# Latent attention, rotary attention with mixture of experts, attention, gated feed-forward

A Trainium2 kernel in raw Bass, and a series of changes to it. Each change is traced through the code, then its result is given.

The kernel runs five stages in turn, `A`, `SB`, `M_`, `SC` and `F_`, and each compute engine steps through a stage with a loop over the B = 4 batch elements. Activations stay in SBUF between stages, and the eight PSUM banks are three `work` banks, three score banks and two value banks. The Tensor engine does the matmuls, the Scalar engine the exponentials and copies, the Vector engine the elementwise work, GpSimd the inverse roots, and the sync engine the DMAs, including the restacking of the bf16 `piece` buffers through DRAM. Order between engines comes from semaphores: a `Tally` turns trip `b` and a position `k` into the count `b * self.per + (self.start + k)`, and `Work` hands its banks out in name order with one ready count for all of them and one free count per bank. Inside the Vector engine, `Steps` raises a step count after an instruction and waits for it at once.

## The inputs

The reference program's inputs, by name, type and shape:

~~~text
L0_attn_x: float32 [4, 512, 128]
L0_attn_w_kv_down: float32 [128, 128]
L0_attn_w_kv_up: float32 [128, 2048]
L0_attn_w_q: float32 [128, 1024]
L0_attn_w_out: float32 [1024, 128]
L0_ffn_ln1_g: float32 [128]
L0_ffn_ln1_b: float32 [128]
L0_ffn_Wqkv: float32 [128, 384]
L0_ffn_Wproj: float32 [128, 128]
L0_ffn_ln2_g: float32 [128]
L0_ffn_ln2_b: float32 [128]
L0_ffn_Wgate: float32 [128, 8]
L0_ffn_W1: float32 [8, 128, 512]
L0_ffn_b1: float32 [8, 512]
L0_ffn_W2: float32 [8, 512, 128]
L0_ffn_b2: float32 [8, 128]
L1_attn_Wq: float32 [128, 128]
L1_attn_Wk: float32 [128, 128]
L1_attn_Wv: float32 [128, 128]
L1_attn_Wo: float32 [128, 128]
L1_attn_bo: float32 [128]
L1_ffn_w_gate: int32 [384, 128]
L1_ffn_w_up: int32 [384, 128]
L1_ffn_w_down: int32 [128, 384]
~~~

## The kernel

This version passes the check below. Parts that the changes do not touch are left out, as marked.

~~~python
from contextlib import ExitStack
import numpy as np
import concourse.bass as bass
from concourse import mybir
F32 = mybir.dt.float32
BF16 = mybir.dt.bfloat16
I32 = mybir.dt.int32
ALU = mybir.AluOpType
ACT = mybir.ActivationFunctionType
AX_X = mybir.AxisListType.X
P = 128
B, T, C = 4, 512, 128
TILES = T // P
HEADS = 16
HD_A = 64
HD_S = C // HEADS
PIECES = 3
STACK = PIECES * PIECES * HD_S
EXPERTS, FFN, CAP = 8, 512, 512
FT = FFN // P
HID = 384
HT = HID // P
EPS = 1e-5
GROUP = 4
PAIR_TILES = 5
ST_TILES = HEADS // 2 * PAIR_TILES
GROUP_TILES = GROUP // 2 * PAIR_TILES
AHEAD = 13
CONSTS = 9
LAG = 2
P_RING = 5
ST_BANKS = 3
PV_BANKS = 2
WORK_BANKS = 3
def pair_tile(n):
    a, k = 2 * (n // PAIR_TILES), n % PAIR_TILES
    return [
        [(a, 0, 0, 512)],
        [(a, 1, 0, 384), (a, 3, 384, 128)],
        [(a + 1, 0, 0, 512)],
        [(a, 2, 0, 256), (a + 1, 2, 256, 256)],
        [(a + 1, 1, 0, 384), (a + 1, 3, 384, 128)],
    ][k]
def max_tile(m):
    a, k = 2 * (m // PAIR_TILES), m % PAIR_TILES
    return [
        [(a, 3, 0, 512)],
        [(a, 2, 0, 384), (a, 0, 384, 128)],
        [(a + 1, 3, 0, 512)],
        [(a, 1, 0, 256), (a + 1, 1, 256, 256)],
        [(a + 1, 2, 0, 384), (a + 1, 0, 384, 128)],
    ][k]
class Tally:
    def __init__(self, sem, per, start=0):
        self.sem, self.per, self.start = sem, per, start
    def at(self, b, k):
        return b * self.per + (self.start + k)
class Work:
    def __init__(self, names, ready, free):
        self.names = names
        self.ready = Tally(ready, len(names))
        uses = [len(range(k, len(names), WORK_BANKS)) for k in range(WORK_BANKS)]
        self.free = [Tally(s, u, 1) for s, u in zip(free, uses)]
        self.index = {name: n for n, name in enumerate(names)}
    def bank(self, name):
        return self.index[name] % WORK_BANKS
    def wait_free(self, eng, b, name):
        n = self.index[name]
        t = self.free[n % WORK_BANKS]
        eng.wait_ge(t.sem, t.at(b, n // WORK_BANKS))
    def wait_copied(self, eng, b, name):
        n = self.index[name]
        t = self.free[n % WORK_BANKS]
        eng.wait_ge(t.sem, t.at(b, n // WORK_BANKS + 1))
    def wait_ready(self, eng, b, name):
        eng.wait_ge(self.ready.sem, self.ready.at(b, self.index[name] + 1))
def attention_tail():
    names = []
    for n in range(ST_TILES + LAG):
        if n + AHEAD < ST_TILES:
            names.append(f"max{n + AHEAD}")
        if n % GROUP_TILES == GROUP_TILES - 2 and n // GROUP_TILES + 1 < HEADS // GROUP:
            names.append(f"turn{n // GROUP_TILES + 1}")
    return names + ["out"]
def attention_head():
    return [f"max{m}" for m in range(GROUP_TILES)] + [f"max{m}" for m in range(GROUP_TILES, AHEAD)] + ["turn0"]
def program(nc, x, w_down, w_upv, w_qT, w_kT, w_out, ln1g, ln1b, b_wq, b_wqr, b_wk, b_wkr, b_wv, b_wo,
            ln2g, ln2b, w_gate, w1, b1, w2, b2, c_wq, c_wk, c_wv, c_wo, c_bo, f_gate, f_up, f_down,
            identf_d, identb_d, mask_d, maskT_d, cos_d, sin_d, sel_d, tri_d, order_d, out):
    with ExitStack() as ctx:
        def sb(name, shape, dt=F32):
            return ctx.enter_context(nc.sbuf_tensor(name, shape, dt))
        def sem(name):
            return ctx.enter_context(nc.semaphore(name))
        work = [ctx.enter_context(nc.psum_tensor(f"work{k}", [P, 512], F32)) for k in range(WORK_BANKS)]
        st = [ctx.enter_context(nc.psum_tensor(f"scores{k}", [P, 512], F32)) for k in range(ST_BANKS)]
        pv = [ctx.enter_context(nc.psum_tensor(f"values{k}", [P, 512], F32)) for k in range(PV_BANKS)]
        X = sb("X", [P, B * TILES, C])
        U = sb("U", [P, B * TILES, C])
        H = sb("H", [P, TILES, C])
# ... lines 101 to 111 left out
        QP = sb("QP", [P, HEADS, T])
        QK = QP[:, :, :].bitcast(BF16).rearrange("p h (s t) -> p s h t", s=2)
        QS, KS = QK[:, 0], QK[:, 1]
        V = sb("V", [P, TILES * 2 * 1152])
        VA = V[:, 0:TILES * HEADS * P].rearrange("p (i h c) -> p i h c", i=TILES, h=HEADS)
        VS = V[:, :].rearrange("p (i s c) -> p i s c", i=TILES, s=2)
        PT = sb("PT", [P, P_RING, 512])
        MX = sb("MX", [P, 2, TILES, GROUP])
        MR = sb("MR", [P, TILES, GROUP])
        MS = sb("MS", [P, TILES, P], BF16)
        MT = sb("MT", [P, 2, T], BF16)
# ... lines 123 to 136 left out
        M = early[:, 0:HEADS * P].rearrange("p (h c) -> p h c", h=HEADS)
# ... lines 138 to 165 left out
        keep = sb("keep", [P, TILES, EXPERTS])
        ge = sb("ge", [P, TILES, EXPERTS])
        geT = sb("geT", [EXPERTS, TILES, P])
        acc = sb("acc", [P, TILES, C])
        scratch = nc.dram_tensor("scratch", [2, PIECES, HEADS, HD_S, T], BF16).ap()
        loaded_x, loaded_a, loaded_const = sem("loaded_x"), sem("loaded_a"), sem("loaded_const")
        loaded_b, loaded_moe, loaded_f = sem("loaded_b"), sem("loaded_moe"), sem("loaded_f")
        setup = sem("setup")
        folded, fold_free = sem("folded"), sem("fold_free")
        zeroed = sem("zeroed")
        stored = sem("stored")
        ffn_weights = sem("ffn_weights")
        class Stage:
# ... lines 179 to 198 left out
        def s_names(rope):
            return (["hT"] + (["q", "qr", "k", "kr"] if rope else ["q", "k"]) + ["v"]
                    + attention_head() + attention_tail())
        m_names = ["hT", "logits", "count", "gT", "b2"] + [f"h{e}.{f}" for e in range(EXPERTS) for f in range(FT)]
        f_names = ["hT"] + [f"{w}{f}" for f in range(HT) for w in "gu"] + ["out"]
        A = Stage("a", a_names, 31, HEADS)
        SB = Stage("b", s_names(True), 29, 2, 2)
        M_ = Stage("m", m_names, 25)
        SC = Stage("c", s_names(False), 23, 2)
        F_ = Stage("f", f_names, 3)
        s_split = {"b": Tally(sem("b_pieces_ready"), 2), "c": Tally(sem("c_pieces_ready"), 2)}
        s_spilt = {"b": Tally(sem("b_pieces_in_dram"), 32), "c": Tally(sem("c_pieces_in_dram"), 32)}
        s_stack = {"b": Tally(sem("b_stacks_ready"), 16 * 18), "c": Tally(sem("c_stacks_ready"), 16 * 18)}
        m_exp = Tally(sem("m_exp_ready"), 1)
        m_masks = Tally(sem("m_masks_ready"), 1)
        m_gate = Tally(sem("m_gates_ready"), 1)
        m_out = Tally(sem("m_expert_ready"), EXPERTS)
        m_acc = Tally(sem("m_expert_added"), EXPERTS, PV_BANKS)
        stages = [A, SB, M_, SC, F_]
        def hid2(e):
            return yT[:, e % 2 * FT:(e % 2 + 1) * FT, :]
        def value_blocks(k):
            i, half = k // 2, k % 2
            dst = VA[:, i, half * 8:(half + 1) * 8, :].rearrange("p (a b) c -> p a (b c)", b=2)
            dst = dst.rearrange("p a (q c) -> p a q c", c=HD_A)[:, :, 0:4:3, :]
            src = work[A.work.bank(f"v{k}")][:, :].rearrange("p (a q c) -> p a q c", q=2, c=HD_A)
            return dst, src
        block = ctx.enter_context(nc.Block())
        @block.sync
        def _(sp):
            for s in stages:
                for t in s.work.free:
                    sp.sem_inc(t.sem, t.start)
            for s in (A, SB, SC):
                for t in (s.probs, s.pv, s.y):
                    sp.sem_inc(t.sem, t.start)
            sp.sem_inc(m_acc.sem, m_acc.start)
            sp.sem_inc(fold_free, WORK_BANKS)
            sp.dma_start(X[:, :, :], x.rearrange("(t p) c -> p t c", p=P)).then_inc(loaded_x, 16)
            for dst, src in ((identf[:, :], identf_d), (identb[:, :], identb_d), (maskb[:, :], mask_d),
                             (maskTb[:, :], maskT_d), (selb[:, :, :], sel_d), (cos[:, :], cos_d),
                             (sin[:, :], sin_d), (trib[:, :], tri_d), (order[:, :, :], order_d)):
                sp.dma_start(dst, src).then_inc(loaded_const, 16)
            for dst, src in ((WqT, w_qT.rearrange("(a p) c -> p a c", p=P)),
                             (WkT, w_kT.rearrange("(a p) c -> p a c", p=P)),
                             (Wd[:, :], w_down), (Wv[:, :], w_upv),
                             (Wo[:, :, :], w_out.rearrange("(a p) c -> p a c", p=P))):
                sp.dma_start(dst, src).then_inc(loaded_a, 16)
            for dst, src in ((BWq, b_wq), (BWqr, b_wqr), (BWk, b_wk), (BWkr, b_wkr), (BWv, b_wv), (BWo, b_wo),
                             (CWq, c_wq), (CWk, c_wk), (CWv, c_wv), (CWo, c_wo),
                             (bos[:, :, :], c_bo.to_broadcast([P, TILES, C])),
                             (ln[:, 0:1], ln1g), (ln[:, 1:2], ln1b), (ln[:, 2:3], ln2g), (ln[:, 3:4], ln2b)):
                sp.dma_start(dst, src).then_inc(loaded_b, 16)
            for dst, src in ((Wg[:, :], w_gate), (W1[:, :, :], w1.rearrange("e d f -> d e f")),
                             (b1s[:, :, :], b1.rearrange("p (e f) -> p e f", e=EXPERTS)),
                             (W2[:, :, :], w2.rearrange("(a p) c -> p a c", p=P)), (b2s[:, :], b2)):
                sp.dma_start(dst, src).then_inc(loaded_moe, 16)
            def stack_pieces(tag):
                with sp.Fori(0, B) as b:
                    for w in range(2):
                        sp.wait_ge(s_split[tag].sem, s_split[tag].at(b, w + 1))
                        sp.dma_start(scratch[w].rearrange("g h d t -> (h d) g t"), piece[:, w, :, :]
                                     ).then_inc(s_spilt[tag].sem, 16)
                        sp.wait_ge(s_spilt[tag].sem, s_spilt[tag].at(b, 16 * (w + 1)))
                        for r in range(PIECES):
                            for g in range(PIECES):
                                row = (r * PIECES + g) * HD_S
                                dst = (QS, KS)[w][row:row + HD_S, :, :]
                                src = scratch[w, (g, r)[w]].rearrange("h d t -> d h t")
                                sp.dma_start(dst, src).then_inc(s_stack[tag].sem, 16)
            stack_pieces("b")
            A.work.wait_copied(sp, B - 1, "out")
            for dst, src in ((WfI[:, 0:HID], f_gate), (WfI[:, HID:2 * HID], f_up),
                             (WfI[:, 2 * HID:3 * HID].rearrange("p (a c) -> p a c", c=C),
                              f_down.rearrange("(a p) c -> p a c", p=P))):
                sp.dma_start(dst, src).then_inc(loaded_f, 16)
            stack_pieces("c")
            with sp.Fori(0, B) as b:
                F_.work.wait_copied(sp, b, "out")
                sp.dma_start(out.rearrange("(t p) c -> p t c", p=P)[:, bass.ds(b * TILES, TILES), :],
                             X[:, bass.ds(b * TILES, TILES), :]).then_inc(stored, 16)
            sp.wait_ge(stored, 16 * B)
        @block.gpsimd
        def _(pool):
            nc.gpsimd.memset(neghalf[:, :], -0.5).then_inc(setup, 1)
            nc.gpsimd.memset(VA, 1.0).then_inc(setup, 1)
            nc.gpsimd.memset(MS[:, :, :], 0.0).then_inc(setup, 1)
            nc.gpsimd.memset(onesb[:, :], 1.0).then_inc(setup, 1)
            nc.gpsimd.memset(before[:, 0, :], 0.0).then_inc(setup, 1)
            pool.wait_ge(setup, 5)
            def inverse_root(s, b, k):
                pool.wait_ge(s.var.sem, s.var.at(b, k + 1))
                nc.gpsimd.tensor_tensor(rstd[:, :], veps[:, :], neghalf[:, :], ALU.pow).then_inc(s.rstd.sem, 1)
            with pool.Fori(0, B) as b:
                inverse_root(A, b, 0)
            A.work.wait_copied(pool, B - 1, "out")
            nc.gpsimd.memset(V[:, :], 0.0).then_inc(zeroed, 1)
            pool.wait_ge(zeroed, 1)
            for i in range(TILES):
                for s in range(2):
                    stripes = VS[:, i, s, 64 - 64 * s:64 - 64 * s + 8 * 136].rearrange("p (h c) -> p h c", c=136)
                    nc.gpsimd.memset(stripes[:, :, 0:HD_S], 1.0).then_inc(zeroed, 1)
            with pool.Fori(0, B) as b:
                inverse_root(SB, b, 0)
                inverse_root(SB, b, 1)
            for s in (M_, SC, F_):
                with pool.Fori(0, B) as b:
                    inverse_root(s, b, 0)
        @block.tensor
        def _(pe):
            def turn_h(s, b):
                pe.wait_ge(s.normed.sem, s.normed.at(b, 1))
                s.work.wait_free(pe, b, "hT")
                for i in range(TILES):
                    last = pe.transpose(work[s.work.bank("hT")][:, i * P:(i + 1) * P], H[:, i, :], identf[:, :])
                last.then_inc(s.work.ready.sem, 1)
            def product(s, b, name, lhsT, rhs):
                s.work.wait_free(pe, b, name)
                pe.matmul(work[s.work.bank(name)][:, :], lhsT, rhs, start=True, stop=True
                          ).then_inc(s.work.ready.sem, 1)
            def max_scores(s, b, m, q_of, k_of):
                name = f"max{m}"
                s.work.wait_free(pe, b, name)
                bank = work[s.work.bank(name)]
                for h, i, c, w in max_tile(m):
                    pe.matmul(bank[:, c:c + w], q_of(h, i * P, (i + 1) * P), k_of(h, 0, w), start=True, stop=False)
                    last = pe.matmul(bank[:, c + w - P:c + w], identb[:, :], maskb[:, :], start=False, stop=True)
                last.then_inc(s.work.ready.sem, 1)
            def turn_max(s, b, g):
                pe.wait_ge(s.pieces.sem, s.pieces.at(b, g + 1))
                s.work.wait_free(pe, b, f"turn{g}")
                bank = work[s.work.bank(f"turn{g}")][:, :].bitcast(BF16)
                for i in range(TILES):
                    last = pe.transpose(bank[:, i * P:(i + 1) * P], MS[:, i, :], identb[:, :])
                last.then_inc(s.work.ready.sem, 1)
            def scores(s, b, n, q_of, k_of):
                g = n // GROUP_TILES
                if n % GROUP_TILES == 0:
                    s.work.wait_copied(pe, b, f"turn{g}")
                pe.wait_ge(s.probs.sem, s.probs.at(b, max(n - ST_BANKS + 1, 0)))
                bank = st[n % ST_BANKS]
                for h, j, c, w in pair_tile(n):
# ... lines 341 to 346 left out
            def values(s, b, n, v_of, per_bank):
                pe.wait_ge(s.probs.sem, s.probs.at(b, n + 1))
                for h, j, c, w in pair_tile(n):
                    use = h // per_bank
                    first = j == 0 and h % per_bank == 0
                    if first:
                        pe.wait_ge(s.y.sem, s.y.at(b, use - PV_BANKS + 1))
                    final = h % per_bank == per_bank - 1 and (j == 2 if h % 2 == 0 else j == 3)
                    last = pe.matmul(pv[use % PV_BANKS][:, T - w:T], v_of(h, j), PT[:, n % P_RING, c:c + w],
                                     start=first, stop=final)
                last.then_inc(s.pv.sem, 1)
# ... lines 358 to 370 left out
            def output(s, b, rows):
                pe.wait_ge(s.y.sem, s.y.at(b, s.y.per))
                s.work.wait_free(pe, b, "out")
                bank = work[s.work.bank("out")]
                for i in range(TILES):
                    for k, (y, w) in enumerate(rows):
                        last = pe.matmul(bank[:, i * C:(i + 1) * C], y[:, i * P:(i + 1) * P], w,
                                         start=k == 0, stop=k == len(rows) - 1)
                last.then_inc(s.work.ready.sem, 1)
            pe.wait_ge(loaded_a, 16 * 5)
            pe.wait_ge(loaded_const, 16 * CONSTS)
            pe.wait_ge(setup, 5)
            for h in range(HEADS):
                if h >= WORK_BANKS:
                    pe.wait_ge(fold_free, h + 1)
                r = slice(64 * (h % 2), 64 * (h % 2) + 64)
                pe.matmul(work[h % WORK_BANKS][:, 0:P], WqT[r, h // 2, :], WkT[r, h // 2, :],
                          start=True, stop=True).then_inc(folded, 1)
# ... lines 389 to 406 left out
            def small_attention(s, tag, names, wv, wo):
                with pe.Fori(0, B) as b:
# ... lines 409 to 417 left out
                    s.work.wait_copied(pe, b, "v")
                    pe.wait_ge(s_stack[tag].sem, s_stack[tag].at(b, 16 * 18))
                    attention(s, b, lambda h, c0, c1: QS[0:STACK, h, c0:c1], lambda h, c0, c1: KS[0:STACK, h, c0:c1],
                              lambda h, j: VS[:, j, h // 8, h % 8 * P:(h % 8 + 1) * P], 8)
# ... lines 422 to 426 left out
            with pe.Fori(0, B) as b:
                s = M_
                turn_h(s, b)
                s.work.wait_copied(pe, b, "hT")
                s.work.wait_free(pe, b, "logits")
                for i in range(TILES):
                    last = pe.matmul(work[s.work.bank("logits")][:, i * EXPERTS:(i + 1) * EXPERTS],
                                     hT[:, i * P:(i + 1) * P], Wg[:, :], start=True, stop=True)
                last.then_inc(s.work.ready.sem, 1)
                pe.wait_ge(m_masks.sem, m_masks.at(b, 1))
                s.work.wait_free(pe, b, "count")
                bank = work[s.work.bank("count")][:, 0:TILES * EXPERTS]
                pe.matmul(bank, trib[:, :], maskb16[:, :, :].rearrange("p i e -> p (i e)"), start=True, stop=False)
                pe.matmul(bank, onesb[:, :], before16[:, :, :].rearrange("p i e -> p (i e)"), start=False, stop=True
                          ).then_inc(s.work.ready.sem, 1)
                pe.wait_ge(m_gate.sem, m_gate.at(b, 1))
                s.work.wait_free(pe, b, "gT")
                for i in range(TILES):
# ... lines 445 to 447 left out
                s.work.wait_free(pe, b, "b2")
                for i in range(TILES):
                    last = pe.matmul(work[s.work.bank("b2")][:, i * C:(i + 1) * C], geT[:, i, :], b2s[:, :],
                                     start=True, stop=True)
                last.then_inc(s.work.ready.sem, 1)
                def expert_out(e):
                    for f in range(FT):
                        s.work.wait_copied(pe, b, f"h{e}.{f}")
                    pe.wait_ge(m_acc.sem, m_acc.at(b, e - PV_BANKS + 1))
                    for i in range(TILES):
                        for f in range(FT):
                            last = pe.matmul(pv[e % PV_BANKS][:, i * C:(i + 1) * C],
                                             hid2(e)[:, f, i * P:(i + 1) * P], W2[:, e * FT + f, :],
                                             start=f == 0, stop=f == FT - 1)
                    last.then_inc(m_out.sem, 1)
# ... lines 463 to 470 left out
            with pe.Fori(0, B) as b:
                s = F_
                turn_h(s, b)
                s.work.wait_copied(pe, b, "hT")
                for f in range(HT):
                    product(s, b, f"g{f}", Wf[:, f * P:(f + 1) * P], hT[:, :])
                    product(s, b, f"u{f}", Wf[:, HID + f * P:HID + (f + 1) * P], hT[:, :])
                for f in range(HT):
                    s.work.wait_copied(pe, b, f"u{f}")
                s.work.wait_free(pe, b, "out")
                for i in range(TILES):
                    for f in range(HT):
                        last = pe.matmul(work[s.work.bank("out")][:, i * C:(i + 1) * C],
                                         hidF[:, f, i * P:(i + 1) * P],
                                         Wf[:, 2 * HID + f * C:2 * HID + (f + 1) * C], start=f == 0, stop=f == HT - 1)
                last.then_inc(s.work.ready.sem, 1)
        @block.scalar
        def _(act):
            def free(s, name):
                return s.work.free[s.work.bank(name)].sem
            def bank(s, name):
                return work[s.work.bank(name)]
            def exponentials(s, b, scale):
                for n in range(ST_TILES):
                    act.wait_ge(s.scores.sem, s.scores.at(b, n + 1))
                    act.wait_ge(s.pv.sem, s.pv.at(b, n - P_RING + 1))
                    nc.scalar.activation(PT[:, n % P_RING, :], st[n % ST_BANKS][:, :], ACT.Exp, scale=scale
                                         ).then_inc(s.probs.sem, 1)
            def copy(s, b, name, dst, src=None):
                s.work.wait_ready(act, b, name)
                nc.scalar.activation(dst, bank(s, name)[:, :] if src is None else src, ACT.Copy
                                     ).then_inc(free(s, name), 1)
            for h in range(HEADS):
                act.wait_ge(folded, h + 1)
                nc.scalar.activation(M[:, h, :], work[h % WORK_BANKS][:, 0:P], ACT.Copy).then_inc(fold_free, 1)
            act.wait_ge(setup, 5)
            with act.Fori(0, B) as b:
                copy(A, b, "hT", hT[:, :])
# ... lines 509 to 515 left out
            def small(s, rope):
                with act.Fori(0, B) as b:
                    if rope:
                        s.work.wait_ready(act, b, "hT")
                        nc.scalar.activation(hT[:, :], bank(s, "hT")[:, :], ACT.Identity, bias=ln[:, 1:2],
                                             scale=ln[:, 0:1]).then_inc(free(s, "hT"), 1)
                    else:
                        copy(s, b, "hT", hT[:, :])
                    s.work.wait_ready(act, b, "v")
                    src = bank(s, "v")[:, :].rearrange("p (i h d) -> p i h d", i=TILES, d=HD_S)
                    for half in range(2):
# ... lines 527 to 529 left out
                    exponentials(s, b, HD_S ** -0.5)
            act.wait_ge(loaded_b, 16 * 15)
            act.wait_ge(zeroed, 1 + 2 * TILES)
            small(SB, True)
            act.wait_ge(loaded_moe, 16 * 5)
            with act.Fori(0, B) as b:
                s = M_
                s.work.wait_ready(act, b, "hT")
                nc.scalar.activation(hT[:, :], bank(s, "hT")[:, :], ACT.Identity, bias=ln[:, 3:4],
                                     scale=ln[:, 2:3]).then_inc(free(s, "hT"), 1)
                s.work.wait_copied(act, b, "logits")
                nc.scalar.activation(gates[:, :, :], lg[:, :, :], ACT.Exp).then_inc(m_exp.sem, 1)
                for e in range(EXPERTS):
                    for f in range(FT):
                        s.work.wait_ready(act, b, f"h{e}.{f}")
                        nc.scalar.activation(hid2(e)[:, f, :], bank(s, f"h{e}.{f}")[:, :], ACT.Gelu,
                                             bias=b1s[:, e, f:f + 1]).then_inc(free(s, f"h{e}.{f}"), 1)
            small(SC, False)
            with act.Fori(0, B) as b:
                s = F_
                copy(s, b, "hT", hT[:, :])
                for f in range(HT):
                    s.work.wait_ready(act, b, f"g{f}")
                    nc.scalar.activation(siluF[:, f, :], bank(s, f"g{f}")[:, :], ACT.Silu
                                         ).then_inc(free(s, f"g{f}"), 1)
        @block.vector
        def _(dve):
            v = nc.vector
            class Steps:
                def __init__(self, s, b):
                    self.s, self.b, self.n = s, b, 0
                def __call__(self, ins):
                    self.n += 1
                    ins.then_inc(self.s.step.sem, 1)
                    dve.wait_ge(self.s.step.sem, self.s.step.at(self.b, self.n))
                def end(self):
                    assert self.n == self.s.step.per, (self.s.step.sem, self.n)
            def free(s, name):
                return s.work.free[s.work.bank(name)].sem
            def bank(s, name):
                return work[s.work.bank(name)]
            def layernorm(s, b, step, k, src, dst):
                for i in range(TILES):
                    last = v.bn_stats(stats[:, i, :], src[:, i, :])
# ... lines 574 to 581 left out
                v.tensor_tensor(veps[:, :], mv[:, :, 1], mean[:, :, 3], ALU.add).then_inc(s.var.sem, 1)
                dve.wait_ge(s.rstd.sem, s.rstd.at(b, k + 1))
                for i in range(TILES):
                    last = v.tensor_scalar(dst[:, i, :], src[:, i, :], mv[:, i, 0:1], rstd[:, i:i + 1],
# ... lines 586 to 600 left out
            def split_maxima(s, b, step, g):
                for m in range(GROUP_TILES * (g + 1) - 3, GROUP_TILES * (g + 1)):
                    s.work.wait_copied(dve, b, f"max{m}")
                mx = MX[:, g % 2]
                p1, p2, p3 = [MS[:, :, 32 * k:32 * k + GROUP] for k in range(PIECES)]
                step(v.tensor_copy(p1, mx))
                step(v.tensor_tensor(MR[:, :, :], mx, p1, ALU.subtract))
                step(v.tensor_copy(p2, MR[:, :, :]))
                v.tensor_tensor(p3, MR[:, :, :], p2, ALU.subtract).then_inc(s.pieces.sem, 1)
            def turned(s, b, g):
                s.work.wait_ready(dve, b, f"turn{g}")
                v.tensor_copy(MT[:, g % 2, :], bank(s, f"turn{g}")[:, :].bitcast(BF16)[:, 0:T]
                              ).then_inc(free(s, f"turn{g}"), 1)
            def normalise(s, b, step, n, use, dst):
                dve.wait_ge(s.pv.sem, s.pv.at(b, n + 1))
                y = slice(64 * (use % 2), 64 * (use % 2) + 64)
                z = slice(64 - 64 * (use % 2), 128 - 64 * (use % 2))
                step(v.reciprocal(rsum[y, :], pv[use % PV_BANKS][z, :]))
                v.tensor_tensor(dst[y, :], pv[use % PV_BANKS][y, :], rsum[y, :], ALU.mult).then_inc(s.y.sem, 1)
            def attention(s, b, step, per_bank, dst_of):
                for m in range(GROUP_TILES):
# ... lines 622 to 640 left out
            with dve.Fori(0, B) as b:
# ... lines 642 to 644 left out
                for h in range(HEADS):
                    if 2 <= h < 2 + 2 * TILES and h % 2 == 1:
                        dst, src = value_blocks(h - 2)
                        s.work.wait_ready(dve, b, f"v{h - 2}")
                        v.tensor_copy(dst, src).then_inc(free(s, f"v{h - 2}"), 1)
                    if h % 2 == 0:
                        s.work.wait_ready(dve, b, f"q{h}")
# ... lines 652 to 658 left out
            def split_operand(s, b, step, w, src, tag):
                step(v.tensor_copy(piece[:, w, 0, :], src))
                step(v.tensor_tensor(rot[:, 0, :], src, piece[:, w, 0, :], ALU.subtract))
                step(v.tensor_copy(piece[:, w, 1, :], rot[:, 0, :]))
                v.tensor_tensor(piece[:, w, 2, :], rot[:, 0, :], piece[:, w, 1, :], ALU.subtract
                                ).then_inc(s_split[tag].sem, 1)
                dve.wait_ge(s_split[tag].sem, s_split[tag].at(b, w + 1))
            dve.wait_ge(loaded_const, 16 * CONSTS)
            A.work.wait_copied(dve, B - 1, "out")
            with dve.Fori(0, B) as b:
                s, step = SB, Steps(SB, b)
                step(layernorm(s, b, step, 0, X[:, bass.ds(b * TILES, TILES), :], Ub))
                layernorm(s, b, step, 1, Ub, H).then_inc(s.normed.sem, 1)
                for w, (name, turn) in enumerate((("q", "qr"), ("k", "kr"))):
                    s.work.wait_ready(dve, b, name)
                    v.tensor_tensor(rot[:, 0, :], bank(s, name)[:, :], cos[:, :], ALU.mult).then_inc(free(s, name), 1)
                    s.work.wait_ready(dve, b, turn)
                    v.tensor_tensor(rot[:, 1, :], bank(s, turn)[:, :], sin[:, :], ALU.mult).then_inc(free(s, turn), 1)
                    s.work.wait_copied(dve, b, name)
                    s.work.wait_copied(dve, b, turn)
# ... lines 679 to 687 left out
            with dve.Fori(0, B) as b:
                s, step = M_, Steps(M_, b)
                layernorm(s, b, step, 0, U[:, bass.ds(b * TILES, TILES), :], H).then_inc(s.normed.sem, 1)
                def spread(row):
                    return row.rearrange("p (i o) -> p i o", o=1).to_broadcast([P, TILES, EXPERTS])
                s.work.wait_ready(dve, b, "logits")
                logits = bank(s, "logits")[:, 0:TILES * EXPERTS].rearrange("p (i e) -> p i e", e=EXPERTS)
                step(v.tensor_reduce(lmax[:, :], logits, AX_X, ALU.max))
                v.tensor_tensor(lg[:, :, :], logits, spread(lmax[:, :]), ALU.subtract
                                ).then_inc(free(s, "logits"), 1)
                dve.wait_ge(m_exp.sem, m_exp.at(b, 1))
                step(v.tensor_reduce(lsum[:, :], gates[:, :, :], AX_X, ALU.add))
                step(v.reciprocal(lsum[:, :], lsum[:, :]))
                step(v.tensor_tensor(gates[:, :, :], gates[:, :, :], spread(lsum[:, :]), ALU.mult))
                def first_peak(src, dst):
                    step(v.tensor_reduce(lmax[:, :], src, AX_X, ALU.max))
                    step(v.tensor_tensor(rank[:, :, :], src, spread(lmax[:, :]), ALU.is_equal))
                    step(v.tensor_tensor(rank[:, :, :], rank[:, :, :], order[:, :, :], ALU.mult))
                    step(v.tensor_reduce(lmax[:, :], rank[:, :, :], AX_X, ALU.max))
                    step(v.tensor_tensor(dst, rank[:, :, :], spread(lmax[:, :]), ALU.is_equal))
# ... lines 708 to 712 left out
                    step(v.tensor_tensor(before[:, i + 1, :], before[:, i, :], maskf[:, i, :], ALU.add))
                v.tensor_copy(maskb16[:, :, :], maskf[:, :, :])
                step(v.tensor_copy(before16[:, :, :], before[:, 0:TILES, :]))
                v.tensor_copy(before[:, 0, :], before[:, TILES, :]).then_inc(m_masks.sem, 1)
                s.work.wait_ready(dve, b, "count")
                count = bank(s, "count")[:, 0:TILES * EXPERTS].rearrange("p (i e) -> p i e", e=EXPERTS)
                v.tensor_scalar(keep[:, :, :], count, float(CAP), None, ALU.is_le).then_inc(free(s, "count"), 1)
                s.work.wait_copied(dve, b, "count")
                step(v.tensor_tensor(keep[:, :, :], keep[:, :, :], maskf[:, :, :], ALU.mult))
                v.tensor_tensor(ge[:, :, :], keep[:, :, :], gates[:, :, :], ALU.mult).then_inc(m_gate.sem, 1)
                s.work.wait_ready(dve, b, "gT")
                v.tensor_copy(geT[:, :, :].rearrange("e i c -> e (i c)"), bank(s, "gT")[0:EXPERTS, :]
                              ).then_inc(free(s, "gT"), 1)
                s.work.wait_ready(dve, b, "b2")
# ... lines 727 to 730 left out
                for e in range(EXPERTS):
                    dve.wait_ge(m_out.sem, m_out.at(b, e + 1))
                    for i in range(TILES):
                        last = v.scalar_tensor_tensor(acc[:, i, :], pv[e % PV_BANKS][:, i * C:(i + 1) * C],
                                                      ge[:, i, e:e + 1], acc[:, i, :], ALU.mult, ALU.add)
                    last.then_inc(m_acc.sem, 1)
                    dve.wait_ge(m_acc.sem, m_acc.at(b, e + 1))
                v.tensor_tensor(X[:, bass.ds(b * TILES, TILES), :], X[:, bass.ds(b * TILES, TILES), :],
                                acc[:, :, :], ALU.add).then_inc(s.done.sem, 1)
                step.end()
            dve.wait_ge(M_.done.sem, B)
            with dve.Fori(0, B) as b:
                s, step = SC, Steps(SC, b)
# ... lines 744 to 754 left out
                s.work.wait_copied(dve, b, "out")
                v.tensor_tensor(xb, xb, acc[:, :, :], ALU.add).then_inc(s.done.sem, 1)
                step.end()
            dve.wait_ge(loaded_f, 16 * 3)
            v.tensor_scalar(Wf[:, :], WfI[:, :], float(np.float32(1.0 / 127.0)), None, ALU.mult).then_inc(ffn_weights, 1)
            dve.wait_ge(SC.done.sem, B)
            with dve.Fori(0, B) as b:
                s, step = F_, Steps(F_, b)
# ... lines 763 to 765 left out
                    s.work.wait_copied(dve, b, f"g{f}")
                    s.work.wait_ready(dve, b, f"u{f}")
                    v.tensor_tensor(hidF[:, f, :], bank(s, f"u{f}")[:, :], siluF[:, f, :], ALU.mult
                                    ).then_inc(free(s, f"u{f}"), 1)
                s.work.wait_ready(dve, b, "out")
                v.tensor_tensor(xb, xb, bank(s, "out")[:, :].rearrange("p (i c) -> p i c", c=C), ALU.add
                                ).then_inc(free(s, "out"), 1)
                step.end()
def constants():
    import ml_dtypes
    bf16 = ml_dtypes.bfloat16
    r = np.arange(P)
    ident = np.eye(P, dtype=np.float32)
    mask = np.where(r[None, :] > r[:, None], np.float32(-1e30), np.float32(0))
    sel = np.zeros((P, GROUP, P), np.float32)
    for k in range(PIECES):
        for j in range(GROUP):
            sel[32 * k + j, j, :] = 1
    inv_freq = np.float32(1.0) / np.float32(10000.0) ** (np.arange(0, HD_S, 2, dtype=np.float32) / np.float32(HD_S))
    ang = np.arange(T, dtype=np.float32)[None, :] * inv_freq.astype(np.float32)[:, None]
    cos = np.tile(np.cos(ang).astype(np.float32), (C // len(inv_freq), 1))
    sin = np.tile(np.sin(ang).astype(np.float32), (C // len(inv_freq), 1))
    tri = (r[:, None] <= r[None, :]).astype(np.float32)
    order = np.broadcast_to(EXPERTS - np.arange(EXPERTS, dtype=np.float32), (P, TILES, EXPERTS))
    return dict(identf=ident, identb=ident.astype(bf16), mask=mask.astype(bf16), maskT=mask.T.astype(bf16),
                cos=cos, sin=sin, sel=sel.astype(bf16), tri=tri.astype(bf16), order=order.astype(np.float32))
def kernel(**inputs):
    import concourse.bacc as _bacc
    from concourse import mybir as _mybir
    from concourse.bass_utils import run_bass_kernel_spmd as _run
    a = {k: np.asarray(v) for k, v in inputs.items()}
    up = a["L0_attn_w_kv_up"]
    hd = HEADS * HD_A
    qkv = a["L0_ffn_Wqkv"].reshape(C, HEADS, 3 * HD_S)
    bq, bk, bv = [qkv[:, :, k * HD_S:(k + 1) * HD_S] for k in range(3)]
    def turned(w):
        return np.concatenate([w[:, :, HD_S // 2:], w[:, :, :HD_S // 2]], axis=2)
    data = {
        "x": a["L0_attn_x"].reshape(B * T, C),
        "w_down": a["L0_attn_w_kv_down"], "w_upv": up[:, hd:],
        "w_qT": a["L0_attn_w_q"].T, "w_kT": up[:, :hd].T, "w_out": a["L0_attn_w_out"],
        "ln1g": a["L0_ffn_ln1_g"].reshape(C, 1), "ln1b": a["L0_ffn_ln1_b"].reshape(C, 1),
        "b_wq": bq.reshape(C, C), "b_wqr": turned(bq).reshape(C, C),
        "b_wk": bk.reshape(C, C), "b_wkr": turned(bk).reshape(C, C), "b_wv": bv.reshape(C, C),
        "b_wo": a["L0_ffn_Wproj"],
        "ln2g": a["L0_ffn_ln2_g"].reshape(C, 1), "ln2b": a["L0_ffn_ln2_b"].reshape(C, 1),
        "w_gate": a["L0_ffn_Wgate"], "w1": a["L0_ffn_W1"],
        "b1": a["L0_ffn_b1"].reshape(EXPERTS * FT, P).T,
        "w2": a["L0_ffn_W2"].reshape(EXPERTS * FFN, C), "b2": a["L0_ffn_b2"],
        "c_wq": a["L1_attn_Wq"], "c_wk": a["L1_attn_Wk"], "c_wv": a["L1_attn_Wv"], "c_wo": a["L1_attn_Wo"],
        "c_bo": a["L1_attn_bo"].reshape(1, 1, C),
        "f_gate": a["L1_ffn_w_gate"].T, "f_up": a["L1_ffn_w_up"].T, "f_down": a["L1_ffn_w_down"].T,
    }
    table = constants()
    sign = np.where(np.arange(C) % HD_S < HD_S // 2, np.float32(-1), np.float32(1))[:, None]
    table["sin"] = table["sin"] * sign
    data.update(table)
    nc = _bacc.Bacc("TRN2", target_bir_lowering=False, num_devices=1)
    arrays, args = {}, []
    for name, value in data.items():
        value = np.ascontiguousarray(value)
        arrays[f"in_{name}"] = value
        args.append(nc.dram_tensor(f"in_{name}", value.shape, _mybir.dt.from_np(value.dtype),
                                   kind="ExternalInput").ap())
    args.append(nc.dram_tensor("out_0", (B * T, C), F32, kind="ExternalOutput").ap())
    program(nc, *args)
    r = _run(nc, [arrays], core_ids=[0])
    return r.results[0]["out_0"].reshape(B, T, C)
~~~

## The check

Each version is built for the chip and then run in the instruction-level simulator with its race detector on. The run must end, and the outputs must be finite and agree with the reference within bounds. A version can fail by a data race (a PSUM bank conflict among them), a semaphore race, a deadlock, NaN or inf, wrong values, a read of memory that it has not written, or a refusal by the build. The simulator fills memory that was never written with NaN and refuses most reads of bytes that still belong to an earlier tile.

## Change 1, to the kernel above

~~~diff
--- before.py
+++ after.py
@@ -212,8 +212,11 @@
         m_exp = Tally(sem("m_exp_ready"), 1)
         m_masks = Tally(sem("m_masks_ready"), 1)
         m_gate = Tally(sem("m_gates_ready"), 1)
+        m_hid = Tally(sem("m_hidden_ready"), EXPERTS * FT)
         m_out = Tally(sem("m_expert_ready"), EXPERTS)
         m_acc = Tally(sem("m_expert_added"), EXPERTS, PV_BANKS)
+        f_silu = Tally(sem("f_silu_ready"), HT)
+        f_hid = Tally(sem("f_hidden_ready"), HT)
         stages = [A, SB, M_, SC, F_]
         def hid2(e):
             return yT[:, e % 2 * FT:(e % 2 + 1) * FT, :]
@@ -662,7 +665,6 @@
                 step(v.tensor_copy(piece[:, w, 1, :], rot[:, 0, :]))
                 v.tensor_tensor(piece[:, w, 2, :], rot[:, 0, :], piece[:, w, 1, :], ALU.subtract
                                 ).then_inc(s_split[tag].sem, 1)
-                dve.wait_ge(s_split[tag].sem, s_split[tag].at(b, w + 1))
             dve.wait_ge(loaded_const, 16 * CONSTS)
             A.work.wait_copied(dve, B - 1, "out")
             with dve.Fori(0, B) as b:
~~~

The change allocates three semaphores, under the tallies `m_hid`, `f_silu` and `f_hid`, and removes the Vector engine's wait on `s_split` at the end of `split_operand`. Two things are to be checked: whether the last subtract's read of `rot[:, 0, :]` is ordered before the next write to that buffer, and whether every reader of `piece[:, w, 2, :]` is still ordered after its write.

The first three instructions of `split_operand` go through `step`, which raises the step count and waits for it. The last one, `v.tensor_tensor(piece[:, w, 2, :], rot[:, 0, :], piece[:, w, 1, :], ALU.subtract`, reads `rot[:, 0, :]` and raises `s_split` instead. The deleted line was the Vector engine's wait for that count, 2b + w + 1.

In `SB`, `for w, (name, turn) in enumerate((("q", "qr"), ("k", "kr"))):` uses the same buffer twice. The "k" pass waits with `s.work.wait_ready(dve, b, name)` and then writes `rot[:, 0, :]` with the `cos` product. That wait counts Tensor engine products, which the "q" subtract does not raise. The Trainium skill's VectorE page calls the drain between Vector instructions a start-to-start gap, no data-visibility fence. The write is therefore unordered with the subtract's read.

For `piece[:, w, 2, :]`, the increment is attached to the subtract, and `sp.wait_ge(s_split[tag].sem, s_split[tag].at(b, w + 1))` stands before the DMA that reads it. That order holds; the `rot` buffer is where the version races.

Verdict: it fails with a data race.

Result: the version failed with a data race.

~~~text
RaceCondition: Single-core race (core 0)
WRITE(rot) without proper synchronization with prior op READ(rot) which is DVE instruction #581, but this WRITE is only synchronized with DVE instructions through #580.
Prior Instruction I-4666 : DVE TensorTensor wait:S[b_vector_step]>=R[DVE_tmp_4663] out=[dt.bfloat16@piece_set+1024:[[3072, 128], [1, 512]]] in=[dt.float32@rot_set:[[1024, 128], [1, 512]], dt.bfloat16@piece_set+512:[[3072, 128], [1, 512]]] op=AluOpType.subtract  update:S[b_pieces_ready]++1
Current Instruction I-4670 : DVE TensorTensor wait:S[b_product_ready]>=R[DVE_tmp_4667] out=[dt.float32@rot_set:[[1024, 128], [1, 512]]] in=[dt.float32@work0_set:[[512, 128], [1, 512]], dt.float32@cos_set:[[512, 128], [1, 512]]] op=AluOpType.mult  update:S[b_bank0_free]++1
~~~

## Change 2, to the kernel above

~~~diff
--- before.py
+++ after.py
@@ -26,7 +26,7 @@
 ST_TILES = HEADS // 2 * PAIR_TILES
 GROUP_TILES = GROUP // 2 * PAIR_TILES
 AHEAD = 13
-CONSTS = 9
+CONSTS, TABLES = 4, 5
 LAG = 2
 P_RING = 5
 ST_BANKS = 3
@@ -86,7 +86,7 @@
     return [f"max{m}" for m in range(GROUP_TILES)] + [f"max{m}" for m in range(GROUP_TILES, AHEAD)] + ["turn0"]
 def program(nc, x, w_down, w_upv, w_qT, w_kT, w_out, ln1g, ln1b, b_wq, b_wqr, b_wk, b_wkr, b_wv, b_wo,
             ln2g, ln2b, w_gate, w1, b1, w2, b2, c_wq, c_wk, c_wv, c_wo, c_bo, f_gate, f_up, f_down,
-            identf_d, identb_d, mask_d, maskT_d, cos_d, sin_d, sel_d, tri_d, order_d, out):
+            ident_d, mask_d, maskT_d, cos_d, sin_d, sel_d, tri_d, order_d, out):
     with ExitStack() as ctx:
         def sb(name, shape, dt=F32):
             return ctx.enter_context(nc.sbuf_tensor(name, shape, dt))
@@ -169,6 +169,7 @@
         acc = sb("acc", [P, TILES, C])
         scratch = nc.dram_tensor("scratch", [2, PIECES, HEADS, HD_S, T], BF16).ap()
         loaded_x, loaded_a, loaded_const = sem("loaded_x"), sem("loaded_a"), sem("loaded_const")
+        loaded_tables = sem("loaded_tables")
         loaded_b, loaded_moe, loaded_f = sem("loaded_b"), sem("loaded_moe"), sem("loaded_f")
         setup = sem("setup")
         folded, fold_free = sem("folded"), sem("fold_free")
@@ -235,9 +236,8 @@
             sp.sem_inc(m_acc.sem, m_acc.start)
             sp.sem_inc(fold_free, WORK_BANKS)
             sp.dma_start(X[:, :, :], x.rearrange("(t p) c -> p t c", p=P)).then_inc(loaded_x, 16)
-            for dst, src in ((identf[:, :], identf_d), (identb[:, :], identb_d), (maskb[:, :], mask_d),
-                             (maskTb[:, :], maskT_d), (selb[:, :, :], sel_d), (cos[:, :], cos_d),
-                             (sin[:, :], sin_d), (trib[:, :], tri_d), (order[:, :, :], order_d)):
+            for dst, src in ((identf[:, :], ident_d), (cos[:, :], cos_d), (sin[:, :], sin_d),
+                             (order[:, :, :], order_d)):
                 sp.dma_start(dst, src).then_inc(loaded_const, 16)
             for dst, src in ((WqT, w_qT.rearrange("(a p) c -> p a c", p=P)),
                              (WkT, w_kT.rearrange("(a p) c -> p a c", p=P)),
@@ -280,6 +280,9 @@
             sp.wait_ge(stored, 16 * B)
         @block.gpsimd
         def _(pool):
+            for dst, src in ((identb[:, :], ident_d), (maskb[:, :], mask_d), (maskTb[:, :], maskT_d),
+                             (selb[:, :, :], sel_d), (trib[:, :], tri_d)):
+                pool.dma_start(dst, src).then_inc(loaded_tables, 16)
             nc.gpsimd.memset(neghalf[:, :], -0.5).then_inc(setup, 1)
             nc.gpsimd.memset(VA, 1.0).then_inc(setup, 1)
             nc.gpsimd.memset(MS[:, :, :], 0.0).then_inc(setup, 1)
@@ -379,6 +382,7 @@
                 last.then_inc(s.work.ready.sem, 1)
             pe.wait_ge(loaded_a, 16 * 5)
             pe.wait_ge(loaded_const, 16 * CONSTS)
+            pe.wait_ge(loaded_tables, 16 * TABLES)
             pe.wait_ge(setup, 5)
             for h in range(HEADS):
                 if h >= WORK_BANKS:
@@ -772,8 +776,6 @@
                                 ).then_inc(free(s, "out"), 1)
                 step.end()
 def constants():
-    import ml_dtypes
-    bf16 = ml_dtypes.bfloat16
     r = np.arange(P)
     ident = np.eye(P, dtype=np.float32)
     mask = np.where(r[None, :] > r[:, None], np.float32(-1e30), np.float32(0))
@@ -787,8 +789,7 @@
     sin = np.tile(np.sin(ang).astype(np.float32), (C // len(inv_freq), 1))
     tri = (r[:, None] <= r[None, :]).astype(np.float32)
     order = np.broadcast_to(EXPERTS - np.arange(EXPERTS, dtype=np.float32), (P, TILES, EXPERTS))
-    return dict(identf=ident, identb=ident.astype(bf16), mask=mask.astype(bf16), maskT=mask.T.astype(bf16),
-                cos=cos, sin=sin, sel=sel.astype(bf16), tri=tri.astype(bf16), order=order.astype(np.float32))
+    return dict(ident=ident, mask=mask, maskT=mask.T, cos=cos, sin=sin, sel=sel, tri=tri, order=order.astype(np.float32))
 def kernel(**inputs):
     import concourse.bacc as _bacc
     from concourse import mybir as _mybir
~~~

The change ships the constant tables as float32 and loads five of them into their BF16 buffers by GpSimd DMAs counted on `loaded_tables`, which the Tensor engine awaits. Two things are to be checked: whether `pool.dma_start` may convert float32 sources into BF16 tiles with the same values, and whether every reader of `identb`, `maskb`, `maskTb`, `selb` and `trib` is ordered after `loaded_tables`.

The five loads are issued as `pool.dma_start(dst, src).then_inc(loaded_tables, 16)`, from the GpSimd queue. The Trainium skill's DMA page ties a cast during DMA to exactly that path. `ident`, `sel` and `tri` hold only 0 and 1, which bf16 represents exactly. `mask` and `maskT` hold 0 and -1e30, converted once from float32 as before, and a bf16 neighbour of -1e30 masks equally well. The dictionary order from `ident` to `order` matches `ident_d` to `order_d` in the signature. The conversion is allowed and keeps the values.

Five DMAs of 16 bring `loaded_tables` to 80, and `pe.wait_ge(loaded_tables, 16 * TABLES)` asks for all 80, so no partial count passes it. It stands before the first fold matmul, ahead of the whole Tensor engine program: `identb` and `maskb` in `max_scores`, `identb` in `turn_max`, `trib` for "count", and any use of `maskTb` or `selb` there. The four loads left on `loaded_const` give 64, equal to 16 * `CONSTS`, and cover `identf`, `cos`, `sin` and `order`; the Tensor engine waits for them here and the Vector engine before its `SB` loop. Every such read is ordered after its load.

Verdict: it passes the check.

Result: the version passed the check.

## Change 3, on top of change 2

~~~diff
--- before.py
+++ after.py
@@ -382,7 +382,6 @@
                 last.then_inc(s.work.ready.sem, 1)
             pe.wait_ge(loaded_a, 16 * 5)
             pe.wait_ge(loaded_const, 16 * CONSTS)
-            pe.wait_ge(loaded_tables, 16 * TABLES)
             pe.wait_ge(setup, 5)
             for h in range(HEADS):
                 if h >= WORK_BANKS:
~~~

The change removes the Tensor engine's wait on `loaded_tables` and keeps its waits on `loaded_a`, `loaded_const` and `setup`. Two things are to be checked: whether reaching 5 on `setup` implies that the GpSimd DMAs into the tables have landed, and whether every Tensor engine read of `identb`, `maskb`, `maskTb`, `selb` and `trib` is ordered after those DMAs.

Five GpSimd memsets, on `neghalf`, `VA`, `MS`, `onesb` and `before`, carry `.then_inc(setup, 1)`. The table loads carry `.then_inc(loaded_tables, 16)` and are issued ahead of them. The Trainium skill's DMA page says that only a DMA's full semaphore increment shows its data has landed. So `setup` at 5 says that five memsets are done and nothing about the loads queued before them.

In the version it starts from, `loaded_tables` has an allocation, the increments and one wait, the deleted line. The other two kept waits count other DMAs: `loaded_a` five weight loads, `loaded_const` the loads of `identf`, `cos`, `sin` and `order`.

The first name in `attention_head()` is `max0`, whose tile is `[(a, 3, 0, 512)]`. After its score matmul, `max_scores` issues `pe.matmul(bank[:, c + w - P:c + w], identb[:, :], maskb[:, :], start=False, stop=True)` into columns 384 to 511. Its `wait_free` counts bank releases. Both operands are read with no order after their DMA writes, `maskb` among them, and the later reads in `turn_max` and of `trib` stand no better.

Verdict: it fails with a data race.

Result: the version failed with a data race.

~~~text
RaceCondition: Single-core race (core 0)
READ(maskb) without proper synchronization with prior op WRITE(maskb) that updates loaded_tables to 32, but this READ only waited on loaded_tables >= 0. The prior op is SDMA packets on SWDGE queue 0 (qPoolDynamic) engines 0,1,2,3,4,5,6,7,8,9,10,11,12,13,14,15 (#1 on engine 0).
Prior Instruction I-227 :  PL DMACopy out=[dt.bfloat16@maskb_set:[[128, 128], [1, 128]]] in=[dt.float32@in_mask_set:[[128, 128], [1, 128]]] queue=qPoolDynamic mode=Copy oob_is_err=True cce_op=AluOpType.bypass single_packet=False ant_dge_precooked=False  update:S[loaded_tables]+=16
[cut]
~~~
